# A change to a kernel

A Trainium2 kernel in raw Bass. Each change is traced through the code before it is run; then its result is given, and at the end why.

## The inputs

From the reference program:

~~~python
kernel_name = 'mk_sandwich_d1_jaxref_r4_c83c6a'
~~~

The reference program's inputs, by name, type and shape:

~~~text
L0_attn_x: float32 [1, 4096, 512]
L0_attn_A_log: float32 [512, 16]
L0_attn_D_skip: float32 [512]
L0_attn_W_x: float32 [512, 96]
L0_attn_W_dt: float32 [64, 512]
L0_attn_b_dt: float32 [512]
L0_ffn_gate_w: float32 [512, 8]
L0_ffn_w1: float32 [8, 512, 2048]
L0_ffn_b1: float32 [8, 2048]
L0_ffn_w2: float32 [8, 2048, 512]
L0_ffn_b2: float32 [8, 512]
L0_ffn_wd: float32 [8, 512, 32]
L0_ffn_wu: float32 [8, 32, 512]
L0_ffn_sw1: float32 [512, 2048]
L0_ffn_sb1: float32 [2048]
L0_ffn_sw2: float32 [2048, 512]
L0_ffn_sb2: float32 [512]
L0_ffn_swd: float32 [512, 32]
L0_ffn_swu: float32 [32, 512]
~~~

## The kernel

This version passes the check below. Parts that the changes do not touch are left out, as marked.

~~~python
from contextlib import ExitStack
import concourse.bass as bass
from concourse import mybir
F32 = mybir.dt.float32
F32R = mybir.dt.float32r
I32 = mybir.dt.int32
ALU = mybir.AluOpType
ACT = mybir.ActivationFunctionType
AXX = mybir.AxisListType.X
P = 128
T, D = 4096, 512
NS, RANK = 16, 64
DT = D // P
CH = 512
CT = CH // P
NCH = T // CH
NT = T // P
E, K = 8, 2
# ... lines 19 to 23 left out
def after(eng, sem, value):
    if isinstance(value, int) and value <= 0:
        return
    eng.wait_ge(sem, value)
def pass_gate(eng, sem, value, gate):
    after(eng, sem, value)
    eng.sem_inc(gate, 1)
def in_pairs(eng, body, first, last, peel=1):
# ... lines 32 to 34 left out
    with eng.Fori(first + peel, last) as i:
# ... lines 36 to 41 left out
def staged(eng, *stages):
# ... lines 43 to 47 left out
    in_pairs(eng, body, 0, NCH // 2, 2)
    for c in range(NCH, NCH + max(lag for lag, _ in stages)):
        for lag, f in stages:
            if c - lag < NCH:
                f((c - lag) // 2, (c - lag) % 2)
def prepare(nc, sem, const, x, A_log, D_skip, W_x, W_dt, b_dt, dt_d, dtx_d, bc_d, sk_d):
    ident, A_neg, eps = const["ident"], const["A_neg"], const["eps"]
    NX = RANK + 2 * NS
    with ExitStack() as ctx:
        def sb(name, shape, dt=F32):
            return ctx.enter_context(nc.sbuf_tensor(name, shape, dt))
# ... lines 59 to 63 left out
        alog = sb("alog", [P, DT, NS])
        dsk = sb("dsk", [P, DT])
        xin, xn, xnT = two("xin", [P, CT, D]), two("xn", [P, CT, D]), two("xnT", [P, DT, CH])
        st, mv = two("st", [P, CT, 6]), two("mv", [P, CT, 2])
        sd, rstd, nmr = two("sd", [P, CT]), two("rstd", [P, CT]), two("nmr", [P, CT])
        xpT = two("xpT", [NX, CH])
        au = two("au", [P, DT, CH])
        w1 = two("w1", [P, DT, CH])
        lg = two("lg", [P, DT, CH])
        rz = two("rz", [P, DT, CH])
        dx = two("dx", [P, DT, CH])
        sk = two("sk", [P, DT, CH])
        psT = [ctx.enter_context(nc.psum_tensor(f"a_psT{q}", [P, CH], F32)) for q in range(2)]
        psX = ctx.enter_context(nc.psum_tensor("a_psX", [P, CH], F32))
        psZ = ctx.enter_context(nc.psum_tensor("a_psZ", [P, DT, CH], F32))
# ... lines 79 to 82 left out
        s_st, s_mv, s_sd, s_rs, s_nm = (sem(f"a_{n}") for n in ("stats", "meanvar", "std", "rstd", "nmr"))
        s_xn, s_xT, s_xnT, s_xp, s_xpT, s_z = (
            sem(f"a_{n}") for n in ("normed", "transposed", "xnT", "xp", "xpT", "z"))
        s_rz, s_az, s_u, s_w1, s_lg, s_d, s_a, s_n, s_dt, s_dx, s_sk = (
            sem(f"a_{n}") for n in ("z_out", "absz", "u", "w1", "ln", "w1_less_1", "relu_ln", "rest", "dt", "dtx", "skip"))
        g_sp, g_pool, g_dve = (sem(f"a_gate_{n}") for n in ("sp", "pool", "dve"))
        s_out = [sem(f"a_stored{q}") for q in range(2)]
        STORES = 5 * 16
        block = ctx.enter_context(nc.Block("prepare"))
        @block.sync
        def _(sp):
            def load(i, q):
                c = i * 2 + q
                pass_gate(sp, s_xn, (c - 1) * CT, g_sp)
                sp.dma_start(xin[q][:, :, :], x[bass.ds(c * CH, CH), :].rearrange("(t p) d -> p t d", p=P))\
                    .then_inc(s_xin[q], 16)
            def store(i, q):
                c = i * 2 + q
                cols = bass.ds(c * CH, CH)
                pass_gate(sp, s_xpT, c + 1, g_sp)
                sp.dma_start(bc_d[:, cols], xpT[q][RANK:NX, :]).then_inc(s_out[q], 16)
                pass_gate(sp, s_sk, (c + 1) * DT, g_sp)
                sp.dma_start(sk_d[:, :, cols].rearrange("a p t -> p a t"), sk[q][:, :, :]).then_inc(s_out[q], 16)
                pass_gate(sp, s_dt, c + 1, g_sp)
                sp.dma_start(dt_d[:, :, cols].rearrange("a p t -> p a t"), lg[q][:, :, :]).then_inc(s_out[q], 16)
                pass_gate(sp, s_dx, c + 1, g_sp)
                for h in range(2):
                    sp.dma_start(dtx_d[2 * h:2 * h + 2, :, cols].rearrange("a p t -> p a t"),
                                 dx[q][:, 2 * h:2 * h + 2, :]).then_inc(s_out[q], 16)
            staged(sp, (0, load), (3, store))
            for q in range(2):
                sp.wait_ge(s_out[q], STORES * NCH // 2)
        @block.gpsimd
        def _(pool):
# ... lines 117 to 122 left out
            def skip(i, q):
# ... lines 124 to 126 left out
                for d in range(DT):
                    nc.gpsimd.tensor_scalar(sk[q][:, d, :], xnT[q][:, d, :], dsk[:, d:d + 1], None, ALU.mult)\
# ... lines 129 to 138 left out
        def _(act):
            with nc.allow_non_contiguous_dma(reason="512 biases and skips"):
                act.dma_start(bdt[:, :], b_dt.rearrange("(t p) -> p t", p=P)).then_inc(s_w, 16)
                act.dma_start(dsk[:, :], D_skip.rearrange("(t p) -> p t", p=P)).then_inc(s_w, 16)
            act.dma_start(wx[:, :, :], W_x.rearrange("(t p) n -> p t n", p=P)).then_inc(s_w, 16)
            act.dma_start(wdt[:, :], W_dt).then_inc(s_w, 16)
            act.dma_start(alog[:, :, :], A_log.rearrange("(t p) n -> p t n", p=P)).then_inc(s_alog, 16)
# ... lines 146 to 149 left out
            def norm(i, q):
                c = i * 2 + q
                act.wait_ge(s_mv, (c + 1) * CT)
                nc.scalar.activation(sd[q][:, :], mv[q][:, :, 1], ACT.Sqrt, bias=eps[:, :]).then_inc(s_sd, 1)
                act.wait_ge(s_nm, c + 1)
                after(act, s_xT, (c - 1) * DT)
                for t in range(CT):
                    nc.scalar.activation(xn[q][:, t, :], xin[q][:, t, :], ACT.Identity, bias=nmr[q][:, t:t + 1],
                                         scale=rstd[q][:, t:t + 1]).then_inc(s_xn, 1)
            def project(i, q):
# ... lines 160 to 163 left out
                nc.scalar.copy(xpT[q][:, :], psX[0:NX, :]).then_inc(s_xpT, 1)
            def decay(i, q):
# ... lines 166 to 170 left out
                nc.scalar.activation(au[q][:, :, :], au[q][:, :, :], ACT.Exp, scale=-1.0).then_inc(s_u, 1)
# ... lines 172 to 177 left out
            staged(act, (2, decay), (0, norm), (1, project), (2, log))
        @block.vector
        def _(dve):
            dve.wait_ge(s_ea, 1)
            nc.vector.tensor_scalar(A_neg[:, :, :], A_neg[:, :, :], -1.0, None, ALU.mult).then_inc(s_A, 1)
            dve.wait_ge(s_w, 64)
            def stats(i, q):
                c = i * 2 + q
                dve.wait_ge(s_xin[q], (i + 1) * 16)
                for t in range(CT):
                    nc.vector.bn_stats(st[q][:, t, :], xin[q][:, t, :]).then_inc(s_st, 1)
                after(dve, s_sd, c - 1)
                for t in range(CT):
                    pass_gate(dve, s_st, c * CT + t + 1, g_dve)
                    nc.vector.bn_aggr(mv[q][:, t, :], st[q][:, t, :]).then_inc(s_mv, 1)
            def scale(i, q):
# ... lines 194 to 196 left out
                nc.vector.reciprocal(rstd[q][:, :], sd[q][:, :]).then_inc(s_rs, 1)
                dve.wait_ge(s_rs, c + 1)
                dve.wait_ge(s_mv, (c + 1) * CT)
                nc.vector.scalar_tensor_tensor(nmr[q][:, :], mv[q][:, :, 0], -1.0, rstd[q][:, :], ALU.mult, ALU.mult)\
                    .then_inc(s_nm, 1)
            def evacuate(i, q):
                c = i * 2 + q
                after(dve, s_xp, c - 1)
                after(dve, s_dx, c - 1)
                after(dve, s_sk, (c - 1) * DT)
                for t in range(DT):
                    dve.wait_ge(s_xT, c * DT + t + 1)
                    nc.vector.tensor_copy(xnT[q][:, t, :], psT[t % 2][:, :]).then_inc(s_xnT, 1)
            def take_z(i, q):
                c = i * 2 + q
                dve.wait_ge(s_z, c + 1)
                after(dve, s_dt, c - 1)
                for t in range(DT):
                    nc.vector.tensor_scalar(rz[q][:, t, :], psZ[:, t, :], bdt[:, t:t + 1], None, ALU.add)\
                        .then_inc(s_rz, 1)
            def one_plus(i, q):
                c = i * 2 + q
                dve.wait_ge(s_u, c + 1)
                after(dve, s_n, c - 1)
                nc.vector.tensor_scalar(w1[q][:, :, :], au[q][:, :, :], 1.0, None, ALU.add).then_inc(s_w1, 1)
            def logs(i, q):
                c = i * 2 + q
                dve.wait_ge(s_lg, c + 1)
                nc.vector.tensor_scalar(w1[q][:, :, :], w1[q][:, :, :], -1.0, None, ALU.add).then_inc(s_d, 1)
                nc.vector.scalar_tensor_tensor(rz[q][:, :, :], rz[q][:, :, :], 0.0, lg[q][:, :, :], ALU.max, ALU.add)\
                    .then_inc(s_a, 1)
            def product(i, q):
                c = i * 2 + q
                dve.wait_ge(s_dt, c + 1)
                nc.vector.tensor_tensor(dx[q][:, :, :], lg[q][:, :, :], xnT[q][:, :, :], ALU.mult).then_inc(s_dx, 1)
            staged(dve, (2, take_z), (0, stats), (3, product), (1, evacuate), (0, scale), (2, one_plus), (2, logs))
        @block.tensor
        def _(pe):
            pe.wait_ge(s_ident, 1)
            pe.wait_ge(s_w, 64)
            def body(i, q):
                c = i * 2 + q
                pe.wait_ge(s_xn, (c + 1) * CT)
                for d in range(DT):
                    after(pe, s_xnT, c * DT + d - 1)
                    for t in range(CT):
                        last = nc.tensor.transpose(psT[d % 2][:, t * P:(t + 1) * P],
                                                   xn[q][:, t, d * P:(d + 1) * P], ident[:, :])
                    last.then_inc(s_xT, 1)
                after(pe, s_xpT, c)
                for d in range(DT):
                    pe.wait_ge(s_xnT, c * DT + d + 1)
                    last = nc.tensor.matmul(psX[0:NX, :], wx[:, d, :], xnT[q][:, d, :],
                                            start=(d == 0), stop=(d == DT - 1))
                last.then_inc(s_xp, 1)
                pe.wait_ge(s_xpT, c + 1)
                after(pe, s_rz, c * DT)
                for d in range(DT):
                    last = nc.tensor.matmul(psZ[:, d, :], wdt[:, d * P:(d + 1) * P], xpT[q][0:RANK, :],
                                            start=True, stop=True)
                last.then_inc(s_z, 1)
# ... lines 258 to 270 stand in the diff
    ident, A_neg, eps, mv1 = const["ident"], const["A_neg"], const["eps"], const["mv_x1"]
    PASSES, UNITS = NCH * DT, NCH * NU
    with ExitStack() as ctx:
        def sb(name, shape, dt=F32):
# ... lines 275 to 284 stand in the diff
        yo = two("yo", [P, CT, D])
        st, mv = sb("b_st", [P, CT, 6]), sb("b_mv", [P, CT, 2])
# ... lines 287 to 300 stand in the diff
        s_out = [sem(f"b_stored{q}") for q in range(2)]
# ... lines 302 to 326 stand in the diff
                after(sp, s_x1, c * CT)
                sp.dma_start(xr[:, :, :], rows(x, c)).then_inc(s_xr, 16)
            def store(c):
# ... lines 330 to 369 stand in the diff
                after(act, s_yn, c * CT)
                nc.scalar.copy(ys[:, :, d * P:(d + 1) * P], psY[:, :, :]).then_inc(s_ys, 1)
            def std(c):
                act.wait_ge(s_mv, (c + 1) * CT)
                nc.scalar.activation(sd[:, :], mv[:, :, 1], ACT.Sqrt, bias=eps[:, :]).then_inc(s_sd, 1)
            def norm(c, t):
                act.wait_ge(s_nm, c + 1)
                after(act, s_out[c % 2], c // 2 * 16)
                nc.scalar.activation(yo[c % 2][:, t, :], ys[:, t, :], ACT.Identity, bias=nmr[:, t:t + 1],
                                     scale=rstd[:, t:t + 1]).then_inc(s_yn, 1)
# ... lines 380 to 395 stand in the diff
                        std(c - 1)
                    if k in (13, 14, 15, 17):
                        norm(c - 1, (13, 14, 15, 17).index(k))
            take(PASSES - 1)
            std(NCH - 1)
            for t in range(CT):
                norm(NCH - 1, t)
        @block.vector
# ... lines 404 to 427 stand in the diff
            def aggregate(c):
                after(dve, s_sd, c)
                dve.wait_ge(s_st, (c + 1) * CT)
                for t in range(CT):
                    nc.vector.bn_aggr(mv[:, t, :], st[:, t, :]).then_inc(s_mv, 1)
            def scale(c):
                dve.wait_ge(s_sd, c + 1)
                after(dve, s_yn, c * CT)
                nc.vector.reciprocal(rstd[:, :], sd[:, :]).then_inc(s_rs, 1)
                dve.wait_ge(s_rs, c + 1)
                nc.vector.scalar_tensor_tensor(nmr[:, :], mv[:, :, 0], -1.0, rstd[:, :], ALU.mult, ALU.mult)\
                    .then_inc(s_nm, 1)
            def residual(c, t):
                if t == 0:
                    dve.wait_ge(s_xr, (c + 1) * 16)
                dve.wait_ge(s_yn, c * CT + t + 1)
                nc.vector.tensor_tensor(yo[c % 2][:, t, :], yo[c % 2][:, t, :], xr[:, t, :], ALU.add).then_inc(s_x1, 1)
            def stats_x1(c, t):
                dve.wait_ge(s_x1, c * CT + t + 1)
                nc.vector.bn_stats(st2[:, t, :], yo[c % 2][:, t, :]).then_inc(s_st2, 1)
            def aggregate_x1(c):
# ... lines 449 to 461 stand in the diff
                    if k == 9:
                        aggregate(c - 1)
                    if k == 12:
                        scale(c - 1)
                    if k in (18, 19, 20, 21):
                        residual(c - 1, k - 18)
                    if k in (22, 23, 24, 25):
                        stats_x1(c - 1, k - 22)
                    if k == 26:
                        aggregate_x1(c - 1)
            for t in range(CT):
                stats(NCH - 1, t)
            aggregate(NCH - 1)
            scale(NCH - 1)
            for t in range(CT):
                residual(NCH - 1, t)
            for t in range(CT):
                stats_x1(NCH - 1, t)
            aggregate_x1(NCH - 1)
        @block.gpsimd
# ... lines 482 to 514 stand in the diff
                                            skip_group_check=True)
                last.then_inc(s_y, 1)
            def add_skip(s):
                loaded(pe, s)
                for t in range(CT):
                    last = nc.tensor.matmul(psY[:, t, :], sk[s % 2][:, t * P:(t + 1) * P], ident[:, :],
                                            start=False, stop=True, is_transpose=True, skip_group_check=True)
                last.then_inc(s_yc, 1)
            for g in range(UNITS):
                add(g)
                if g % NS == NS - 1:
                    add_skip(g // NS)
J = FC + 1
BT = 4
SB = T // (BT * P)
ST = SLOTS // P
EB = ((0, 2), (2, 4), (6, 4))
PIECES = 4 + 2 * FC
L3 = 3 * LR
RING = 4
FRONT = (2, 6, 10, 14)
HOT = 4
PICKED = 4 + 6 * K
LEAD, TRAIL = 3, 2
def experts(nc, sem, const, w, x1_d, xt_d, sh_d, y_d):
    ident, eps, mv1 = const["ident"], const["eps"], const["mv_x1"]
    wgt, row_g = const["wgt"], const["row_g"]
    with ExitStack() as ctx:
        def sb(name, shape, dt=F32, where=ctx):
            return where.enter_context(nc.sbuf_tensor(name, shape, dt))
        W1h, W1l = sb("W1h", [P, FC, DT, P], F32R), sb("W1l", [P, FC, DT, P], F32R)
        W2h, W2l = sb("W2h", [P, FC, D], F32R), sb("W2l", [P, FC, D], F32R)
        L1h, L1l = sb("L1h", [P, DT, P], F32R), sb("L1l", [P, DT, P], F32R)
        L2 = sb("L2", [L3, D], F32R)
        X = [(sb(f"X{n}h", [P, DT, r], F32R), sb(f"X{n}l", [P, DT, r], F32R)) for n, r in (("a", 512), ("b", 512))]
        h32 = sb("h32", [P, 512])
        hh = [sb(f"hh{q}", [P, 512], F32R) for q in range(2)]
        hl = [sb(f"hl{q}", [P, 512], F32R) for q in range(2)]
        raw = [sb(f"raw{q}", [P, 512]) for q in range(RING)]
        xrow = [sb(f"xrow{q}", [P, D]) for q in range(2)]
        yst = [sb(f"yst{q}", [P, D]) for q in range(2)]
        b2bc = sb("b2bc", [P, D])
        lg = sb("lg", [P, NT, E])
        b1T = sb("b1T", [P, (E + 1) * FC])
        b1e = sb("b1e", [P, FC])
        graw = sb("graw", [P, DT, E])
        rs1, nm1 = sb("rs1", [P, NT]), sb("nm1", [P, NT])
        slot_tok = sb("slot_tok", [P, E * ST])
        idx = sb("idx", [P, ST], I32)
        rt = ExitStack()
        OH = sb("OH", [P, K, NT, E], F32, rt)
        RA = sb("RA", [P, K, NT, E], F32, rt)
        RB = sb("RB", [P, K, NT, E], F32, rt)
        U, ones = sb("U", [P, P], F32, rt), sb("ones", [P, P], F32, rt)
        m8, r8, w8 = sb("m8", [P, NT], F32, rt), sb("r8", [P, NT], F32, rt), sb("w8", [P, E], F32, rt)
        mx, pos = sb("mx", [P, K, NT], F32, rt), sb("pos", [P, K, NT], F32, rt)
        tok, tok_f = sb("tok", [P, NT], I32, rt), sb("tok_f", [P, NT], F32, rt)
        count_i = RA[:, :, :, :].rearrange("p k t e -> p (k t e)").bitcast(I32)[:, 0:P]
        count_f = U
        late = RB[:, 1, :, :].rearrange("p t e -> p (t e)").bitcast(I32)
        row_i = late[:, 0:K * NT].rearrange("p (k t) -> p k t", k=K)
        hl_i = late[:, K * NT:3 * K * NT].rearrange("p (h k t) -> p h k t", h=2, k=K)
# ... lines 577 to 579 left out
        X.append((sb("Xch", [P, DT, 256], F32R), sb("Xcl", [P, DT, 256], F32R)))
        low1 = [xrow[0][:, k * P:(k + 1) * P] for k in range(HOT)]
        high1 = [xrow[1][:, k * P:k * P + E * ST] for k in range(HOT)]
        psH = [ctx.enter_context(nc.psum_tensor(f"c_psH{q}", [P, 512], F32)) for q in range(2)]
        psT = [ctx.enter_context(nc.psum_tensor(f"c_psT{q}", [P, DT, P], F32)) for q in range(2)]
        psY = [ctx.enter_context(nc.psum_tensor(f"c_psY{t}", [P, D], F32)) for t in range(BT)]
# ... lines 586 to 603 left out
        g_sp, g_pool, g_pe, g_act, g_dve = (sem(f"c_gate_{n}") for n in ("sp", "pool", "pe", "act", "dve"))
        block = ctx.enter_context(nc.Block("experts"))
# ... lines 606 to 612 left out
        def piece(wset, w_):
            W1, W2, WD, WU = wset
            r = raw[w_ % RING]
            if w_ < 2:
                a = slice(2 * w_, 2 * w_ + 2)
# ... lines 618 to 621 left out
            if w_ < 4:
                a = slice((w_ - 2) * 256, (w_ - 1) * 256)
# ... lines 624 to 639 left out
        def _(sp):
            def load_chunk(s, wset, j):
                for w_ in pieces_of(j):
                    pass_gate(sp, s_wlo, s * PIECES + w_ - RING + 1, g_sp)
                    src, view = piece(wset, w_)[:2]
                    if w_ in (2, 3):
                        for g in range(2):
                            sp.dma_start(view[g * LR:(g + 1) * LR, :], src).then_inc(s_raw[w_ % RING], 16)
                        view = view[2 * LR:L3, :]
                    sp.dma_start(view, src).then_inc(s_raw[w_ % RING], 16)
# ... lines 650 to 673 left out
            def bias2(e, at):
                pass_gate(sp, s_yev, at["t0"], g_sp)
                sp.dma_start(b2bc[:, :], w["b2"][bass.ds(e, 1), :].rearrange("o d -> (o d)").partition_broadcast(P))\
# ... lines 677 to 679 left out
            sp.dma_start(b2bc[:, :], w["sb2"].partition_broadcast(P)).then_inc(s_b2, 16)
# ... lines 681 to 683 left out
            for j in range(J):
                load_chunk(0, SHARED_W, j)
                if j - 2 in FRONT:
                    row_in(1, FRONT.index(j - 2))
                if j - 4 in FRONT:
                    row_out(1, FRONT.index(j - 4))
# ... lines 690 to 712 left out
        def _(act):
            def convert(s, w_, used=None):
# ... lines 715 to 718 left out
                nc.scalar.copy(hi, view).then_inc(s_whi, 1)
            def convert_chunk(s, j, old=None):
                for w_ in pieces_of(j):
                    convert(s, w_, None if old is None else old["B"] * J + j + 1)
# ... lines 723 to 728 left out
            def x_hi(at, xb, used, t):
# ... lines 730 to 732 left out
                nc.scalar.copy(X[xb][0][:, :, t * P:(t + 1) * P], psT[t % 2][:, :, :]).then_inc(s_xhi, 1)
            def run(at, b1, logits=False, nxt=None, wset=None, lead=False, extra=None):
                G, n = at["B"] * J, at["n"]
                for j in range(J):
                    if lead and j + LEAD < J:
                        convert_chunk(0, j + LEAD)
                    if nxt and nxt[3] and j + 1 in FRONT:
                        nxt[3](FRONT.index(j + 1))
                    act.wait_ge(s_mm1, G + j + 1)
                    after(act, s_hlo, G + j)
                    if j == 0:
                        nc.scalar.activation(h32[0:L3, 0:n * P], psH[0][0:L3, 0:n * P], ACT.Gelu).then_inc(s_gelu, 1)
                        if logits:
                            nc.scalar.copy(h32[L3:L3 + E, :], psH[0][L3:L3 + E, :]).then_inc(s_lT, 1)
# ... lines 747 to 751 left out
                    if nxt and j - 1 in FRONT and FRONT.index(j - 1) < nxt[0]["n"]:
                        x_hi(*nxt[:3], FRONT.index(j - 1))
# ... lines 754 to 763 left out
            nc.scalar.copy(L1h[:, :, L3:L3 + E], graw[:, :, :]).then_inc(s_ghi, 1)
# ... lines 765 to 769 left out
            nc.scalar.copy(b1T[:, 0:E * FC], psH[0][:, 0:E * FC]).then_inc(s_b1, 1)
            act.wait_ge(s_bt, 2)
            nc.scalar.copy(b1T[:, E * FC:], psH[1][:, 0:FC]).then_inc(s_b1, 1)
# ... lines 773 to 788 left out
            def expert_blocks(e, last=False):
# ... lines 790 to 792 left out
                nc.scalar.copy(b1e[:, :], b1T[:, bass.ds(e * FC, FC)]).then_inc(s_b1e, 1)
# ... lines 794 to 859 left out
        def _(dve):
            def x_lo(at, xb, t):
                dve.wait_ge(s_xhi, at["t0"] + t + 1)
                cols = slice(t * P, (t + 1) * P)
                nc.vector.tensor_tensor(X[xb][1][:, :, cols], psT[t % 2][:, :, :], X[xb][0][:, :, cols].bitcast(F32),
                                        ALU.subtract).then_inc(s_xlo, 1)
            def run(at, bias_count, logits=False, nxt=None, extra=None):
                G, n = at["B"] * J, at["n"]
                for j in range(J):
                    a = (slice(0, P), slice(0, n * P))
                    after(dve, s_mm2, G + j - 1 if j >= 2 else G)
                    dve.wait_ge(s_gelu, G + j + 1)
                    if j == 0:
                        two, third = ((slice(*r), a[1]) for r in ((0, 2 * LR), (2 * LR, L3)))
                        nc.vector.tensor_copy(hh[0][two], h32[two])
                        nc.vector.tensor_copy(hl[0][third], h32[third]).then_inc(s_hhi, 1)
                        dve.wait_ge(s_hhi, G + 1)
                        nc.vector.tensor_tensor(hh[0][third], h32[third], hl[0][third].bitcast(F32), ALU.subtract)\
                            .then_inc(s_hlo, 1)
                    else:
                        nc.vector.tensor_copy(hh[j % 2][a], h32[a]).then_inc(s_hhi, 1)
                        dve.wait_ge(s_hhi, G + j + 1)
# ... lines 882 to 887 left out
                    if nxt and j - 1 in FRONT and FRONT.index(j - 1) < nxt[0]["n"]:
                        x_lo(*nxt, FRONT.index(j - 1))
# ... lines 890 to 892 left out
                dve.wait_ge(s_mm2, G + J)
# ... lines 894 to 897 left out
            count = [0]
            def step(ins):
                count[0] += 1
                ins.then_inc(s_v, 1)
                dve.wait_ge(s_v, count[0])
# ... lines 903 to 912 left out
            def probabilities():
# ... lines 914 to 916 left out
                step(v.tensor_tensor(lg[:, :, :], lg[:, :, :], over_e(r8[:, :]), ALU.mult))
            def pick(k):
                step(v.tensor_reduce(wgt[:, k, :], lg[:, :, :], AXX, ALU.max))
                step(v.tensor_tensor(RB[:, k, :, :], lg[:, :, :], over_e(wgt[:, k, :]), ALU.is_equal))
                step(v.tensor_tensor(RB[:, k, :, :], RB[:, k, :, :], w8b, ALU.mult))
                step(v.tensor_reduce(mx[:, k, :], RB[:, k, :, :], AXX, ALU.max))
                step(v.tensor_tensor(OH[:, k, :, :], RB[:, k, :, :], over_e(mx[:, k, :]), ALU.is_equal))
                if k + 1 < K:
                    step(v.scalar_tensor_tensor(lg[:, :, :], OH[:, k, :, :], -2.0, lg[:, :, :], ALU.mult, ALU.add))
                else:
                    assert count[0] == PICKED
# ... lines 928 to 933 left out
            def sums(k):
                for e in range(E):
                    step(v.tensor_tensor_scan(RA[:, k, :, e], ones[:, 0:NT], RB[:, k, :, e], 0.0, ALU.mult, ALU.add))
            def places():
# ... lines 938 to 941 left out
                step(v.tensor_tensor(RA[:, :, :, :], RA[:, :, :, :], OH[:, :, :, :], ALU.mult))
                step(v.tensor_reduce(pos[:, :, :].rearrange("p k t -> p (k t)"),
                                     RA[:, :, :, :].rearrange("p k t e -> p (k t) e"), AXX, ALU.add))
            def table_rows():
                keep, row, far = (RB[:, 0, i * 8:(i + 1) * 8, :].rearrange("p (k a) e -> p k (a e)", k=K)
                                  for i in range(3))
                step(v.tensor_scalar(keep, pos[:, :, :], float(CAP), None, ALU.is_lt))
                step(v.tensor_tensor(wgt[:, :, :], wgt[:, :, :], keep, ALU.mult))
                for k in range(K):
                    step(v.tensor_scalar(row[:, k, :], mx[:, k, :], -float(SLOTS), float(E * SLOTS + k * CAP),
                                         ALU.mult, ALU.add))
                step(v.tensor_tensor(row, row, pos[:, :, :], ALU.add))
                step(v.tensor_tensor(far, row, keep, ALU.mult))
                step(v.tensor_copy(row_g[:, :, :], far))
                step(v.tensor_scalar(far, keep, -float(E * SLOTS), float(E * SLOTS), ALU.mult, ALU.add))
# ... lines 957 to 965 left out
            def find_slots():
                dve.wait_ge(s_rows, 1)
                for g in range(K * NT):
# ... lines 969 to 972 left out
                    v.tensor_scalar(high1[g % HOT], count_f[:, 0:E * ST], hl_f[:, 0, k, t:t + 1], tok_f[:, t:t + 1],
                                    ALU.is_equal, ALU.mult).then_inc(s_high, 1)
# ... lines 975 to 981 left out
            nc.vector.scalar_tensor_tensor(nm1[:, :], mv1[:, :, 0], -1.0, rs1[:, :], ALU.mult, ALU.mult)\
# ... lines 983 to 1007 left out
        def _(pe):
# ... lines 1009 to 1025 left out
            def run(at, xb, s, logits=False, nxt=None, extra=None):
                G, n = at["B"] * J, at["n"]
                Xh, Xl = X[xb]
                cols = slice(0, n * P)
                def up(j):
                    pe.wait_ge(s_wlo, s * PIECES + (4 if j == 0 else 4 + 2 * j))
                    after(pe, s_gelu, G + j - 1 if j >= 2 else G)
# ... lines 1033 to 1041 left out
                    products(psH[j % 2][:, cols], [((wh[:, d, :], wl[:, d, :]), (Xh[:, d, cols], Xl[:, d, cols]))
                                                   for d in range(DT)]).then_inc(s_mm1, 1)
                def down(j):
                    if j == 0:
                        after(pe, s_yev, at["t0"])
                    pe.wait_ge(s_hlo, G + j + 1)
                    for t in range(n):
                        c = slice(t * P, (t + 1) * P)
# ... lines 1050 to 1058 left out
                for j in range(J):
# ... lines 1060 to 1067 left out
                    if nxt and j in FRONT and FRONT.index(j) < nxt["n"]:
                        t = FRONT.index(j)
# ... lines 1070 to 1107 left out
def combine(nc, sem, const, x1_d, sh_d, y_d, out):
    wgt, row_g, eps = const["wgt"], const["row_g"], const["eps"]
    N, G = 6, 2
    NG = NT // G
    with ExitStack() as ctx:
        def ring(name, *shape):
            return [ctx.enter_context(nc.sbuf_tensor(f"d_{name}{q}", [P, G, *shape], F32)) for q in range(N)]
        y0, y1, shr, x1r = ring("y0", D), ring("y1", D), ring("sh", D), ring("x1", D)
        st, mv, sd, rs, nm = ring("st", 6), ring("mv", 2), ring("sd"), ring("rs"), ring("nm")
        s_g0, s_g1, s_l, s_o = ([sem(f"d_{n}{q}") for q in range(N)]
                                for n in ("first_gathered", "second_gathered", "loaded", "stored"))
        s_a, s_b, s_c, s_st, s_mv, s_sd, s_rs, s_nm, s_n, s_x = (
            sem(f"d_{n}") for n in ("w0y0", "w1y1", "sum", "stats", "meanvar", "std", "rstd", "nmr", "normed", "x2"))
        block = ctx.enter_context(nc.Block("combine"))
        @block.sync
        def _(sp):
            def rows(a, g):
                return a[g * G * P:(g + 1) * G * P, :].rearrange("(t p) d -> p t d", p=P)
            def store(g):
                sp.wait_ge(s_x, (g + 1) * G)
                sp.dma_start(rows(out, g), y0[g % N][:, :, :]).then_inc(s_o[g % N], 16)
            for g in range(NG):
                q = g % N
                after(sp, s_x, (g - N + 1) * G)
# ... lines 1132 to 1135 left out
            for g in range(NG - N + 2, NG):
                store(g)
            for q in range(N):
                sp.wait_ge(s_o[q], len(range(q, NG, N)) * 16)
        @block.gpsimd
        def _(pool):
            for g in range(NG):
                q = g % N
                after(pool, s_o[q], g // N * 16)
                for k, (dst, s_g) in enumerate(((y0, s_g0), (y1, s_g1))):
                    for t in range(G):
                        nc.gpsimd.indirect_dma_start(
                            out=dst[q][:, t, :], out_offset=None, in_=y_d[:, :],
                            in_offset=bass.IndirectOffsetOnAxis(ap=row_g[:, k, g * G + t:g * G + t + 1], axis=0),
                            bounds_check=E * SLOTS - 1).then_inc(s_g[q], 16)
        @block.scalar
        def _(act):
            def weigh(g):
                q = g % N
                act.wait_ge(s_g0[q], (g // N + 1) * G * 16)
                for t in range(G):
                    nc.scalar.mul(y0[q][:, t, :], y0[q][:, t, :], wgt[:, 0, g * G + t:g * G + t + 1]).then_inc(s_a, 1)
            def norm(g):
                q = g % N
                act.wait_ge(s_mv, (g + 1) * G)
                nc.scalar.activation(sd[q][:, :], mv[q][:, :, 1], ACT.Sqrt, bias=eps[:, :]).then_inc(s_sd, 1)
                act.wait_ge(s_nm, g + 1)
                for t in range(G):
                    nc.scalar.activation(y0[q][:, t, :], y0[q][:, t, :], ACT.Identity, bias=nm[q][:, t:t + 1],
                                         scale=rs[q][:, t:t + 1]).then_inc(s_n, 1)
            for g in range(NG):
                weigh(g)
                if g >= 1:
                    norm(g - 1)
            norm(NG - 1)
        @block.vector
        def _(dve):
            v = nc.vector
            def add(g):
                q = g % N
                dve.wait_ge(s_g1[q], (g // N + 1) * G * 16)
                for t in range(G):
                    dve.wait_ge(s_a, g * G + t + 1)
                    v.scalar_tensor_tensor(y0[q][:, t, :], y1[q][:, t, :], wgt[:, 1, g * G + t:g * G + t + 1],
                                           y0[q][:, t, :], ALU.mult, ALU.add).then_inc(s_b, 1)
                dve.wait_ge(s_l[q], (g // N + 1) * 32)
                for t in range(G):
                    dve.wait_ge(s_b, g * G + t + 1)
                    v.scalar_tensor_tensor(y0[q][:, t, :], shr[q][:, t, :], 0.2, y0[q][:, t, :], ALU.mult, ALU.add)\
                        .then_inc(s_c, 1)
                for t in range(G):
                    dve.wait_ge(s_c, g * G + t + 1)
                    v.bn_stats(st[q][:, t, :], y0[q][:, t, :]).then_inc(s_st, 1)
                for t in range(G):
                    dve.wait_ge(s_st, g * G + t + 1)
                    v.bn_aggr(mv[q][:, t, :], st[q][:, t, :]).then_inc(s_mv, 1)
            def scale(g):
                q = g % N
                dve.wait_ge(s_sd, g + 1)
                v.reciprocal(rs[q][:, :], sd[q][:, :]).then_inc(s_rs, 1)
                dve.wait_ge(s_rs, g + 1)
                v.scalar_tensor_tensor(nm[q][:, :], mv[q][:, :, 0], -1.0, rs[q][:, :], ALU.mult, ALU.mult)\
                    .then_inc(s_nm, 1)
            def residual(g):
                q = g % N
                for t in range(G):
                    dve.wait_ge(s_n, g * G + t + 1)
                    v.tensor_tensor(y0[q][:, t, :], y0[q][:, t, :], x1r[q][:, t, :], ALU.add).then_inc(s_x, 1)
            for g in range(NG):
                add(g)
                if g >= 1:
                    scale(g - 1)
                if g >= 2:
                    residual(g - 2)
            scale(NG - 1)
            residual(NG - 2)
            residual(NG - 1)
_INS = dict(x="L0_attn_x", A_log="L0_attn_A_log", D_skip="L0_attn_D_skip", W_x="L0_attn_W_x", W_dt="L0_attn_W_dt",
            b_dt="L0_attn_b_dt", gate="L0_ffn_gate_w", w1="L0_ffn_w1", b1="L0_ffn_b1", w2="L0_ffn_w2", b2="L0_ffn_b2",
            wd="L0_ffn_wd", wu="L0_ffn_wu", sw1="L0_ffn_sw1", sb1="L0_ffn_sb1", sw2="L0_ffn_sw2", sb2="L0_ffn_sb2",
            swd="L0_ffn_swd", swu="L0_ffn_swu")
def program(nc, a, out):
    with ExitStack() as ctx:
        def sem(name):
            return ctx.enter_context(nc.semaphore(name))
        def dram(name, shape, dt=F32):
            return nc.dram_tensor(name, shape, dt).ap()
        dt_d, dtx_d = dram("dt_d", (DT, P, T)), dram("dtx_d", (DT, P, T))
        bc_d, sk_d = dram("bc_d", (2 * NS, T)), dram("sk_d", (DT, P, T))
        x1_d, xt_d, sh_d = dram("x1_d", (T, D)), dram("xt_d", (T, D)), dram("sh_d", (T, D))
        y_d = dram("y_d", (E * SLOTS, D))
        const = {n: ctx.enter_context(nc.sbuf_tensor(n, s, d)) for n, s, d in (
# ... lines 1228 to 1235 stand in the diff
def kernel(**inputs):
    import numpy as np
    import concourse.bacc as bacc
    from concourse.bass_utils import run_bass_kernel_spmd
    nc = bacc.Bacc("TRN2", target_bir_lowering=False, num_devices=1)
    arrays = {short: np.ascontiguousarray(inputs[name]) for short, name in _INS.items()}
    arrays["x"] = arrays["x"].reshape(T, D)
    arrays = {f"in_{short}": v for short, v in arrays.items()}
    aps = {n[3:]: nc.dram_tensor(n, v.shape, F32, kind="ExternalInput").ap() for n, v in arrays.items()}
    out = nc.dram_tensor("out", (T, D), F32, kind="ExternalOutput").ap()
    program(nc, aps, out)
    r = run_bass_kernel_spmd(nc, [arrays], core_ids=[0])
    return r.results[0]["out"].reshape(1, T, D)
~~~

## The check

Each version is built for the chip and then run in the instruction-level simulator with its race detector on. The run must end, and the outputs must be finite and agree with the reference within bounds. A version can fail by a data race, a semaphore race, a deadlock, NaN or inf, wrong values, a read of memory that it has not written, or a refusal by the build. The simulator fills memory that was never written with NaN and refuses most reads of bytes that still belong to an earlier tile. The race detector takes semaphore waits and drains, with what follows from them, as order. Queue order serves between TensorE's matmuls and transposes, except in the row-tile case below; on another engine it does not order a compute instruction's write after an earlier compute instruction's read, whatever the distance. It also counts as data races, when nothing orders them, two engines on one PSUM bank and 32-partition quadrant, reads included; two matmuls from different row tiles of one tiling mode into one bank and quadrant; and two Pool instructions in which different Q7 cores both read or both write the same 16 partitions, the cores being counted from each operand's start partition. A wait on an engine's compute instruction covers its earlier compute instructions. Most reads of SBUF or PSUM bytes last written under another tensor's name are refused, padding included.

## Change 1, to the kernel above

~~~diff
--- before.py
+++ after.py
@@ -258,13 +258,15 @@
             staged(pe, (1, body))
 NU = NS * DT
 POOL_N = (0, 3, 6, 8, 11, 14)
-U_RING, H_RING, PR_RING = 5, 8, 4
+NP = len(POOL_N)
+COLUMN = POOL_N + tuple(n for n in range(NS) if n not in POOL_N)
+U_RING, PR_RING = 5, 6
 U_LEAD = 3
-TG = 4
-def pool_drives(g):
+TG, NG, T_RING = 2, NS // 2, 9
+def pool_weighs(g):
     return g % NS in POOL_N
 def pool_count(g):
-    return g // NS * len(POOL_N) + sum(n < g % NS for n in POOL_N)
+    return g // NS * NP + sum(n < g % NS for n in POOL_N)
 def dve_count(g):
     return g - pool_count(g)
 def scan(nc, sem, const, x, dt_d, dtx_d, bc_d, sk_d, x1_d):
@@ -275,10 +277,10 @@
             return ctx.enter_context(nc.sbuf_tensor(name, shape, dt))
         def two(name, shape):
             return [sb(f"{name}{q}", shape) for q in range(2)]
-        Bt, Ct = sb("Bt", [P, NS, CH]), sb("Ct", [P, NS, CH])
+        tab = [sb(f"tab{k}", [P, 2, TG, CH]) for k in range(T_RING)]
         dts, dtx, sk = two("dts", [P, CH]), two("dtxs", [P, CH]), two("sks", [P, CH])
         u = [sb(f"u{k}", [P, CH]) for k in range(U_RING)]
-        h = sb("h", [P, H_RING, CH])
+        h = sb("h", [P, NP, CH])
         pr = [sb(f"pr{k}", [P, CH]) for k in range(PR_RING)]
         carry = sb("carry", [P, NU])
         ys, xr = sb("ys", [P, CT, D]), sb("xr", [P, CT, D])
@@ -287,14 +289,13 @@
         st2 = sb("b_st2", [P, CT, 6])
         sd, rstd, nmr = sb("b_sd", [P, CT]), sb("b_rstd", [P, CT]), sb("b_nmr", [P, CT])
         psA = [ctx.enter_context(nc.psum_tensor(f"b_psA{q}", [P, CH], F32)) for q in range(2)]
-        psX = ctx.enter_context(nc.psum_tensor("b_psX", [P, CH], F32))
         psY = ctx.enter_context(nc.psum_tensor("b_psY", [P, CT, P], F32))
         s_ld = [sem(f"b_pass_loaded{q}") for q in range(2)]
-        s_tab = [sem(f"b_tables_loaded{j}") for j in range(NS // TG)]
+        s_tab = [sem(f"b_tables_loaded{k}") for k in range(T_RING)]
         s_xr = sem("b_residual_loaded")
         s_c0 = sem("b_carry_zero")
-        s_dA, s_px, s_uv, s_up, s_h, s_ca, s_p, s_y, s_yc = (
-            sem(f"b_{n}") for n in ("dA", "dtx_in_psum", "u_of_dve", "u_of_pool", "h", "carries", "hC",
+        s_dA, s_u, s_h, s_cd, s_cp, s_pd, s_pp, s_y, s_yc = (
+            sem(f"b_{n}") for n in ("dA", "u", "h", "carry_of_psum", "carries_of_ring", "hC_of_dve", "hC_of_pool",
                                     "y_added", "pass_added"))
         s_ys, s_st, s_mv, s_sd, s_rs, s_nm, s_yn, s_x1, s_st2, s_mv1 = (
             sem(f"b_{n}") for n in ("y_out", "stats", "meanvar", "std", "rstd", "nmr", "normed", "x1", "stats2", "meanvar_x1"))
@@ -302,25 +303,29 @@
         block = ctx.enter_context(nc.Block("scan"))
         def loaded(eng, s):
             eng.wait_ge(s_ld[s % 2], (s // 2 + 1) * 48)
-        def table_loaded(eng, g):
-            if g % NU < NS:
-                eng.wait_ge(s_tab[g % NS // TG], (g // NU + 1) * 32)
+        def table(g):
+            G = g // NU * NG + g % NS // TG
+            return tab[G % T_RING], s_tab[G % T_RING], (G // T_RING + 1) * 32
+        def column(g):
+            return g % NU // NS * NS + COLUMN.index(g % NS)
         @block.sync
         def _(sp):
             def load_pass(s):
                 c, d, q = s // DT, s % DT, s % 2
                 cols = slice(c * CH, (c + 1) * CH)
-                after(sp, s_p, (s - 1) * NS)
                 after(sp, s_yc, s - 1)
                 sp.dma_start(dts[q][:, :], dt_d[d, :, cols]).then_inc(s_ld[q], 16)
                 sp.dma_start(dtx[q][:, :], dtx_d[d, :, cols]).then_inc(s_ld[q], 16)
                 sp.dma_start(sk[q][:, :], sk_d[d, :, cols]).then_inc(s_ld[q], 16)
-            def load_tables(c, j):
-                cols, n = slice(c * CH, (c + 1) * CH), slice(j * TG, (j + 1) * TG)
-                after(sp, s_p, (c - 1) * NU + (DT - 1) * NS + (j + 1) * TG if c else 0)
-                sp.dma_start(Bt[:, n, :], bc_d[n, cols].partition_broadcast(P)).then_inc(s_tab[j], 16)
-                sp.dma_start(Ct[:, n, :], bc_d[NS + j * TG:NS + (j + 1) * TG, cols].partition_broadcast(P))\
-                    .then_inc(s_tab[j], 16)
+            def load_table(G):
+                c, j = G // NG, G % NG
+                old = G - T_RING
+                if old >= 0:
+                    sp.wait_ge(s_y, old // NG * NU + (DT - 1) * NS + (old % NG + 1) * TG)
+                for k in range(2):
+                    src = bc_d[k * NS + j * TG:k * NS + (j + 1) * TG, c * CH:(c + 1) * CH]
+                    sp.dma_start(tab[G % T_RING][:, k, :, :], src.partition_broadcast(P))\
+                        .then_inc(s_tab[G % T_RING], 16)
             def rows(a, c):
                 return a[c * CH:(c + 1) * CH, :].rearrange("(t p) d -> p t d", p=P)
             def load_residual(c):
@@ -330,40 +335,41 @@
                 sp.wait_ge(s_x1, (c + 1) * CT)
                 sp.dma_start(rows(x1_d, c), yo[c % 2][:, :, :]).then_inc(s_out[c % 2], 16)
             load_pass(0)
-            for j in range(NS // TG):
-                load_tables(0, j)
+            for G in range(T_RING):
+                load_table(G)
             load_pass(1)
             load_residual(0)
             for s in range(1, PASSES):
                 if s + 1 < PASSES:
                     load_pass(s + 1)
-                if s % DT == 2 and s > DT:
+                if s % DT == 1 and s > DT:
                     store(s // DT - 1)
                     load_residual(s // DT)
-                if s % DT == DT - 1 and s + 1 < PASSES:
-                    for j in range(NS // TG):
-                        load_tables(s // DT + 1, j)
+                if s % DT == DT - 1:
+                    for G in range(s // DT * NG + T_RING, min((s // DT + 1) * NG + T_RING, NCH * NG)):
+                        load_table(G)
             store(NCH - 1)
             for q in range(2):
                 sp.wait_ge(s_out[q], 16 * NCH // 2)
         @block.scalar
         def _(act):
             def decay(g):
-                s, n = g // NS, g % NS
+                s, n, old = g // NS, g % NS, g - 2
                 if n == 0:
                     loaded(act, s)
-                after(act, s_h, g - 1)
+                if old >= 0 and pool_weighs(old):
+                    act.wait_ge(s_h, old + 1)
+                if old >= 0 and not pool_weighs(old):
+                    act.wait_ge(s_pd, dve_count(old) + 1)
+                    nc.scalar.copy(carry[:, column(old):column(old) + 1], psA[g % 2][:, CH - 1:CH]).then_inc(s_cd, 1)
+                    act.wait_ge(s_cd, dve_count(old) + 1)
                 nc.scalar.activation(psA[g % 2][:, :], dts[s % 2][:, :], ACT.Exp,
                                      scale=A_neg[:, s % DT, n:n + 1]).then_inc(s_dA, 1)
-            def keep(g):
-                k, o = g % NU, g % H_RING
-                act.wait_ge(s_h, g + 1)
-                nc.scalar.copy(carry[:, k - 3:k + 1], h[:, o - 3:o + 1, CH - 1:CH].rearrange("p a b -> p (a b)"))\
-                    .then_inc(s_ca, 1)
-            def spread(s):
-                loaded(act, s)
-                after(act, s_uv, dve_count(s * NS))
-                nc.scalar.copy(psX[:, :], dtx[s % 2][:, :]).then_inc(s_px, 1)
+            def keep(s, o):
+                k = s % DT * NS
+                act.wait_ge(s_h, s * NS + POOL_N[o + 2] + 1)
+                nc.scalar.copy(carry[:, k + o:k + o + 3], h[:, o:o + 3, CH - 1:CH].rearrange("p a b -> p (a b)"))\
+                    .then_inc(s_cp, 1)
             def take(s):
                 c, d = s // DT, s % DT
                 act.wait_ge(s_yc, s + 1)
@@ -380,16 +386,15 @@
             act.wait_ge(s_c0, 1)
             decay(0)
             decay(1)
-            spread(0)
             for g in range(UNITS):
                 s, n, c, k = g // NS, g % NS, g // NU, g % NU
                 if g + 2 < UNITS:
                     decay(g + 2)
-                if g % 4 == 3:
-                    keep(g)
-                if n == 14 and s + 1 < PASSES:
-                    spread(s + 1)
-                if n == 4 and s > 0:
+                if n == 7:
+                    keep(s, 0)
+                if n == 15:
+                    keep(s, 3)
+                if n == 0 and s > 0:
                     take(s - 1)
                 if c > 0:
                     if k == 10:
@@ -404,24 +409,28 @@
         def _(dve):
             nc.vector.memset(carry[:, :], 0.0).then_inc(s_c0, 1)
             dve.wait_ge(s_c0, 1)
-            def drive(g):
-                s, n = g // NS, g % NS
-                dve.wait_ge(s_px, s + 1)
-                table_loaded(dve, g)
-                after(dve, s_h, g - U_RING + 1)
-                nc.vector.tensor_tensor(u[g % U_RING][:, :], psX[:, :], Bt[:, n, :], ALU.mult).then_inc(s_uv, 1)
             def recur(g):
-                k = g % NU
+                k, q = column(g), g % 2
                 dve.wait_ge(s_dA, g + 1)
-                if pool_drives(g):
-                    dve.wait_ge(s_up, pool_count(g) + 1)
+                dve.wait_ge(s_u, g + 1)
+                if pool_weighs(g):
+                    i = pool_count(g)
+                    after(dve, s_pp, i - NP + 1)
+                    after(dve, s_cp, i // 3 - 1)
+                    if g >= NU:
+                        dve.wait_ge(s_cp, (i - NP * DT) // 3 + 1)
+                    out = h[:, i % NP, :]
                 else:
-                    dve.wait_ge(s_uv, dve_count(g) + 1)
-                after(dve, s_p, g - H_RING + 1)
-                if g >= H_RING:
-                    dve.wait_ge(s_ca, (g - H_RING) // 4 + 1)
-                nc.vector.tensor_tensor_scan(h[:, g % H_RING, :], psA[g % 2][:, :], u[g % U_RING][:, :],
+                    if g >= NU:
+                        dve.wait_ge(s_cd, dve_count(g - NU) + 1)
+                    out = psA[q][:, :]
+                nc.vector.tensor_tensor_scan(out, psA[q][:, :], u[g % U_RING][:, :],
                                              carry[:, k:k + 1], ALU.mult, ALU.add).then_inc(s_h, 1)
+            def weigh(g):
+                dve.wait_ge(s_h, g + 1)
+                after(dve, s_y, g - PR_RING + 1)
+                nc.vector.tensor_tensor(pr[g % PR_RING][:, :], psA[g % 2][:, :], table(g)[0][:, 1, g % TG, :], ALU.mult)\
+                    .then_inc(s_pd, 1)
             def stats(c, t):
                 dve.wait_ge(s_ys, (c + 1) * DT)
                 nc.vector.bn_stats(st[:, t, :], ys[:, t, :]).then_inc(s_st, 1)
@@ -449,13 +458,11 @@
                 dve.wait_ge(s_st2, (c + 1) * CT)
                 for t in range(CT):
                     nc.vector.bn_aggr(mv1[:, c * CT + t, :], st2[:, t, :]).then_inc(s_mv1, 1)
-            if not pool_drives(0):
-                drive(0)
             for g in range(UNITS):
                 c, k = g // NU, g % NU
-                if g + 1 < UNITS and not pool_drives(g + 1):
-                    drive(g + 1)
                 recur(g)
+                if not pool_weighs(g):
+                    weigh(g)
                 if c > 0:
                     if k in (5, 6, 7, 8):
                         stats(c - 1, k - 5)
@@ -482,33 +489,37 @@
         def _(pool):
             def drive(g):
                 s, n = g // NS, g % NS
-                if n == POOL_N[0]:
+                tg, s_t, count = table(g)
+                if n == 0:
                     loaded(pool, s)
-                if g % NU < NS:
-                    pool.wait_ge(s_tab[n // TG], (g // NU + 1) * 32)
+                if g % NU < NS and n % TG == 0:
+                    pool.wait_ge(s_t, count)
                 after(pool, s_h, g - U_RING + 1)
-                nc.gpsimd.tensor_tensor(u[g % U_RING][:, :], dtx[s % 2][:, :], Bt[:, n, :], ALU.mult).then_inc(s_up, 1)
+                nc.gpsimd.tensor_tensor(u[g % U_RING][:, :], dtx[s % 2][:, :], tg[:, 0, n % TG, :], ALU.mult)\
+                    .then_inc(s_u, 1)
             def weigh(g):
-                n = g % NS
-                table_loaded(pool, g)
+                i = pool_count(g)
                 pool.wait_ge(s_h, g + 1)
                 after(pool, s_y, g - PR_RING + 1)
-                nc.gpsimd.tensor_tensor(pr[g % PR_RING][:, :], h[:, g % H_RING, :], Ct[:, n, :], ALU.mult)\
-                    .then_inc(s_p, 1)
+                nc.gpsimd.tensor_tensor(pr[g % PR_RING][:, :], h[:, i % NP, :], table(g)[0][:, 1, g % TG, :], ALU.mult)\
+                    .then_inc(s_pp, 1)
             for g in range(U_LEAD):
-                if pool_drives(g):
-                    drive(g)
+                drive(g)
             for g in range(UNITS):
-                if g + U_LEAD < UNITS and pool_drives(g + U_LEAD):
+                if g + U_LEAD < UNITS:
                     drive(g + U_LEAD)
-                weigh(g)
+                if pool_weighs(g):
+                    weigh(g)
         @block.tensor
         def _(pe):
             def add(g):
                 s, n = g // NS, g % NS
                 if n == 0:
                     after(pe, s_ys, s)
-                pe.wait_ge(s_p, g + 1)
+                if pool_weighs(g):
+                    pe.wait_ge(s_pp, pool_count(g) + 1)
+                else:
+                    pe.wait_ge(s_pd, dve_count(g) + 1)
                 for t in range(CT):
                     last = nc.tensor.matmul(psY[:, t, :], pr[g % PR_RING][:, t * P:(t + 1) * P], ident[:, :],
                                             start=(n == 0 and t == 0), stop=False, is_transpose=True,
@@ -1228,8 +1239,14 @@
             ("ident", [P, P], F32), ("eps", [P, 1], F32), ("mv_x1", [P, NT, 2], F32),
             ("wgt", [P, K, NT], F32), ("row_g", [P, K, NT], I32))}
         with nc.sbuf_tensor("A_neg", [P, DT, NS], F32) as const["A_neg"]:
-            prepare(nc, sem, const, a["x"], a["A_log"], a["D_skip"], a["W_x"], a["W_dt"], a["b_dt"],
+            own = []
+            def sem_of_prepare(name):
+                own.append(nc.alloc_semaphore(name=name))
+                return own[-1]
+            prepare(nc, sem_of_prepare, const, a["x"], a["A_log"], a["D_skip"], a["W_x"], a["W_dt"], a["b_dt"],
                     dt_d, dtx_d, bc_d, sk_d)
+            nc.clear_and_free_semaphores(own)
+            nc.all_engine_barrier()
             scan(nc, sem, const, a["x"], dt_d, dtx_d, bc_d, sk_d, x1_d)
         experts(nc, sem, const, a, x1_d, xt_d, sh_d, y_d)
         combine(nc, sem, const, x1_d, sh_d, y_d, out)
~~~

### Trace

1. Hunks in order.
 - Constants: NP=6, COLUMN, PR_RING 4→6, TG=2, NG=8, T_RING=9, pool_weighs.
 - Buffers: tab[0..8] replaces Bt/Ct; h has 6 slots; psX is gone. Semaphores become s_u, s_cd, s_cp, s_pd, s_pp, with s_tab per slot.
 - SP: load_pass loses its s_p wait, load_table gates on s_y, store moves from s%4==2 to s%4==1.
 - ACT: decay also saves the carry out of psA, keep(s, o) takes three columns, spread is gone.
 - ACT loop: keeps at n==7 and n==15, and take moves from n==4 to n==0.
 - DVE: drive is gone, recur writes psA in place or h, weigh is new.
 - Pool: drives every unit, weighs six of sixteen. PE waits on s_pp or s_pd.
 - program: prepare's semaphores are allocated separately, then cleared and freed, then a barrier.

2. Space. tab is 9*2*2*512*4 = 73728 bytes per partition against 65536 before. h falls by 4096 and pr grows by 4096. Growth is 8 KiB, and scan's large buffers come to about 151 KiB, below 208 KiB. PSUM needs 2+4 tiles of at most one bank each and loses one.

3. Table slots. G=0..8 load at the start into distinct slots. G=9 reuses slot 0 and waits s_y >= 0+48+2 = 50, that is add(49), the last use of chunk 0's n=0,1. G=16 has old=7 and waits for 64. Can Pool block on G=9 before s_y reaches 50? drive(66) is issued at Pool iteration 63, after weigh(62), and nothing up to add(49) needs it. Count for G=9 is (9//9+1)*32 = 64, matching two loads of two DMAs. This closes.

4. Does DVE's weigh read tab without waiting on s_tab? It follows recur, which has `dve.wait_ge(s_u, g + 1)`; Pool issued that drive after `pool.wait_ge(s_t, count)`, for both halves. The order follows through s_u.

5. load_pass without s_p: pass s overwrites pass s-2's slot and waits s_yc >= s-1, which is add_skip(s-2). PE had by then waited on s_pd/s_pp for all of that pass, which imply recur, drive and decay. All readers are covered.

6. psA. decay(g+2) overwrites psA[g%2]. For g=0 (Pool unit) it waits s_h 1. For g=1 (DVE unit) it waits s_pd 1, copies the last column to carry, waits s_cd 1, then writes. ACT and DVE accesses to the bank are thus separated. The in-place scan reads and writes the same elements; DVE operands in PSUM are legal, with one PSUM tensor input each (u and the table are SBUF).

7. Carries and h. Pool unit i uses slot i%6, and COLUMN puts Pool units in columns 0..5, matching `carry[:, k + o:k + o + 3]`. For i=6 recur wants s_pp 1 and s_cp 1: keep(0,0), issued at g=7. For i=11 it wants s_cp 2: keep(0,3), at g=15. At g=64, i=24 and s_cp >= (24-24)//3+1 = 1. DVE unit g=65 wants s_cd >= dve_count(1)+1 = 1. All are supplied earlier.

8. pr and u rings. Writing pr slot g%6 waits s_y >= g-5, so add(g-6) is complete. u slot g%5 waits s_h >= g-4, so recur(g-5) is complete. The pr wait holds for either engine; u is written by Pool alone.

9. The moved take. It now sits under `if n == 0 and s > 0: take(s - 1)`. Its lines are `act.wait_ge(s_yc, s + 1)`, then `after(act, s_yn, c * CT)` with c = s//DT, then a copy into ys. In chunk 0, c=0 and the s_yn wait vanishes. take(0), take(1), take(2) run at g=16, 32, 48, and take(3) at g=64 still has c=3//4=0.

10. First take with c=1: take(4), at s=5, n=0, so g=80 and k = 80%64 = 16. It waits s_yn >= 4. Who increments s_yn? Only `norm`, on ACT itself, under `if k in (13, 14, 15, 17)`, a line the diff leaves in place. By g=80 the calls made are norm(0,0) at g=77, norm(0,1) at g=78 and norm(0,2) at g=79, so s_yn is 3. norm(0,3) comes at k=17, g=81, behind the wait in ACT's own stream.

11. Could anything else raise s_yn? The tail `for t in range(CT): norm(NCH - 1, t)` is later still, and no other printed engine increments it. Was the old placement different? n==4 put take(4) at k=20, after k=17, so the fourth norm was already issued. The move to n==0 crosses the k=17 call. ACT therefore stops at g=80 on every schedule.

12. Is the point reached? norm(0,·) needs s_nm from scale at k==12, which needs std at k==10 and aggregate at k==9, which need stats at k=5..8 on s_ys 4, supplied by take(3) at g=64. SP at s=4 loads pass 5 on s_yc 4, and the store at s=5 comes after load_pass(6), which waits on s_yc 5. Nothing blocks before g=80. Afterwards DVE lacks decay(83) and residual(0,3) lacks s_yn 4, PE's add(80) waits s_ys 5, and SP's store(0) waits s_x1 4. All wait on ACT.

13. Store at s=5: residual runs at k=18..21, within pass 5. It needs passes already loaded and would have been satisfiable apart from step 10.

14. Semaphore clear between prepare and scan: it follows the Block's end and precedes a barrier. How the Block's end orders engines is not printed and the Trainium skill does not say; this stays a small risk of a semaphore race or a build complaint.

15. Weighing: rings, tables, carries and banks close on their waits. The self-wait in ACT's program order is certain: s_yn >= 4 at g=80 with three increments issued and the fourth behind it at g=81. The forecast is a deadlock.

Verdict before the run: it deadlocks (chance of passing: 3 in 100).

### Result

The version deadlocked.

~~~text
DeadlockException: Deadlock detected!
simulate(): machine quiescent with 17 timeline(s) still parked — deadlock:
  core 0 I-1208: parked on SemWait { wait: SyncWait { sync_type: semaphore, id: 129, ant_name: Some("b_x1"), wait_mode: sem_ge_imm, wait_value: Some(4), wait_reg: None }, receive_overhead_ns: 0 }
  core 0 I-1791: parked on SemWait { wait: SyncWait { sync_type: semaphore, id: 128, ant_name: Some("b_normed"), wait_mode: sem_ge_imm, wait_value: Some(4), wait_reg: None }, receive_overhead_ns: 8 }
  core 0 I-3996: parked on SemWait { wait: SyncWait { sync_type: semaphore, id: 113, ant_name: Some("b_dA"), wait_mode: sem_ge_imm, wait_value: Some(84), wait_reg: None }, receive_overhead_ns: 11 }
[cut]
~~~

## Trying a fix

Step 10 found it: `b_normed` at 4 is ACT's wait in take(4), `b_dA` at 84 is DVE's in recur(83), `b_x1` at 4 is SP's in store(0). The message is cut there. A repair must issue take(4) after norm(0,3); n==2 is the first such place.

~~~diff
--- before.py
+++ after.py
@@ -395,5 +395,5 @@
                 if n == 15:
                     keep(s, 3)
-                if n == 0 and s > 0:
+                if n == 2 and s > 0:
                     take(s - 1)
                 if c > 0:
~~~

take(4) now comes at g=82, after the norm of k=17. Before it, decay(84) needs weigh(82), which needs s_y at 77, reached before PE's add(80) waits for s_ys 5. DVE's stats at k=5 still find take(3) issued at k=2. No count or buffer changes. What remains is a race in later chunks that the deadlock hid; the printed waits show none in scan. Chance of passing: 86 in 100.

The patched version passed the check.

The run confirms that `take(4)` at g=82, behind the norm of k=17, ends the deadlock, and that no race hid behind it; the patched version was not run on a chip. The patch cures the fault. It gives up two of the four units by which the change moved `take`, so the copy is issued at n=2 and the first add of the next pass, gated by `after(pe, s_ys, s)`, stays behind it. The fourth norm could be moved instead, but only to a k below 16, since `take` stands before the norms within one iteration.

## Why change 1 failed

One in-order stream cannot satisfy its own earlier wait. The rule comes from the code, and the Trainium skill's PSUM page calls the ScalarE queue strict FIFO, so a chip would hang too (not run). Before the change, `n == 4` put `take(4)` at k=20, past the last norm at k=17; that placement let the wait for `s_yn` be met, and the diff left the norm positions as they were.

The trace in hindsight. The forecast was right. Steps 9 to 11 decided it, and their counts hold. Step 12's "DVE lacks decay(83)" also holds. Step 2 is false in "2+4 tiles of at most one bank each": the printed scan has three PSUM tiles, `psA` twice and `psY`, down from four with `psX`. Step 14 rested on the unprinted end of the Block; the patched version keeps those semaphore lines and passes, which settles the doubt for the checker and not for the chip.

To carry over. When a call with a semaphore wait is moved earlier in an engine's stream, check on every trip where the wait is above zero that no increment it needs depends on an instruction behind it in that stream. Where the same engine makes the increments, count those that it has issued by that point.
